# A change to a kernel

A Trainium2 kernel in raw Bass. Each change is traced through the code before it is run; then its result is given, and at the end why.

## The inputs

From the reference program:

~~~python
kernel_name = 'mk_decoder_postln_d2_seqx_r4_4818c7'
~~~

The reference program's inputs, by name, type and shape:

~~~text
x: float32 [32, 128, 256]
ctx_1024: float32 [32, 128, 256]
L0_attn_Wg: float32 [256, 256]
L0_attn_bg: float32 [256]
L0_attn_Wv: float32 [256, 256]
L0_attn_bv: float32 [256]
L0_attn_Wo: float32 [256, 256]
L0_attn_bo: float32 [256]
L0_xattn_Wq: float32 [256, 256]
L0_xattn_bq: float32 [256]
L0_xattn_Wk: float32 [256, 256]
L0_xattn_bk: float32 [256]
L0_xattn_Wv: float32 [256, 256]
L0_xattn_bv: float32 [256]
L0_xattn_Wo: float32 [256, 256]
L0_xattn_bo: float32 [256]
L0_ffn_w_int8: int32 [256, 256]
L0_ffn_weight_scale: float32 []
L0_ffn_bias: float32 [256]
L1_attn_ln_w: float32 [256]
L1_attn_ln_b: float32 [256]
L1_attn_v_w: float32 [512, 256]
L1_attn_v_b: float32 [512]
L1_attn_mx_w: float32 [1152, 256]
L1_attn_mx_b: float32 [1152]
L1_attn_h_w: float32 [256, 512]
L1_attn_h_b: float32 [256]
L1_attn_qk_gamma: float32 [2, 128]
L1_attn_qk_beta: float32 [2, 128]
L1_attn_ema_delta: float32 [256, 16, 1]
L1_attn_ema_alpha: float32 [256, 16, 1]
L1_attn_ema_beta: float32 [256, 16, 1]
L1_attn_ema_gamma: float32 [256, 16]
L1_attn_ema_omega: float32 [256]
L1_attn_rb_alpha: float32 [1, 128]
L1_attn_rb_beta: float32 [1, 128]
L1_xattn_Wq: float32 [1024, 256]
L1_xattn_bq: float32 [1024]
L1_xattn_Wk: float32 [1024, 256]
L1_xattn_bk: float32 [1024]
L1_xattn_Wv: float32 [1024, 256]
L1_xattn_bv: float32 [1024]
L1_xattn_Wo: float32 [256, 1024]
L1_xattn_bo: float32 [256]
L1_ffn_router_w: float32 [8, 256]
L1_ffn_w1: float32 [8, 256, 1024]
L1_ffn_w2: float32 [8, 1024, 256]
~~~

## The kernel

This version passes the check below. Parts that the changes do not touch are left out, as marked.

~~~python
import math
from contextlib import ExitStack
import numpy as np
import concourse.bass as bass
from concourse import mybir
F32 = mybir.dt.float32
BF16 = mybir.dt.bfloat16
I32 = mybir.dt.int32
U32 = mybir.dt.uint32
ALU = mybir.AluOpType
ACT = mybir.ActivationFunctionType
AX = mybir.AxisListType
P = 128
B, S, D = 32, 128, 256
TILES = B * S // P
H = 16
HALF = H // 2
# ... lines 18 to 35 left out
def item_done(eng, sem, n, inc=1):
    eng.wait_ge(sem, (n + 1) * inc)
def slot_free(eng, sem, n, depth, inc=1):
    if type(n) is int and n < depth:
        return
    eng.wait_ge(sem, (n + (1 - depth)) * inc)
# ... lines 42 to 44 left out
    def sb(self, name, shape, dt=F32):
        return self.stack.enter_context(self.nc.sbuf_tensor(f"{self.name}_{name}", shape, dt))
# ... lines 47 to 61 left out
def bcast(row, n=P):
# ... lines 63 to 76 left out
        kit = Kit(nc, stack, "l0a")
# ... lines 78 to 87 left out
        kit = Kit(nc, stack, "l0ap")
# ... lines 89 to 91 left out
        xt = kit.sb("xt", [P, 2, D])
# ... lines 93 to 96 left out
        ps_t = [kit.ps(f"ps_t{u}", [P, D]) for u in range(2)]
        ps_gv = [kit.ps(f"ps_gv{u}", [P, 2 * D]) for u in range(2)]
        w_loaded, b_loaded, made = kit.sem("w_loaded"), kit.sem("b_loaded"), kit.sem("ident_made")
        x_loaded = [kit.sem(f"x_loaded{u}") for u in range(2)]
        xt_ready, xt_copied, gv_ready = kit.sem("xt_ready"), kit.sem("xt_copied"), kit.sem("gv_ready")
# ... lines 102 to 180 left out
        kit = Kit(nc, stack, "l0ah")
        identb = kit.sb("identb", [P, P], BF16)
        ones = kit.sb("ones", [P, P])
        after = kit.sb("after", [P, P])
# ... lines 185 to 206 left out
        neg, half, eps = (kit.sb(n, [P, G]) for n in ("neg", "half", "eps"))
# ... lines 208 to 469 left out
def l0_xattn(nc, x_in, ctx, wq, wk, wv, wo, bq, bk, bv, bo, parity, kv, x_out):
    G = 4
    NG, GP, PAIRS = TILES // G, G * P, H // 2
    with ExitStack() as stack:
        kit = Kit(nc, stack, "l0x")
# ... lines 475 to 501 left out
        neg, half, eps = (kit.sb(n, [P, G]) for n in ("neg", "half", "eps"))
# ... lines 503 to 518 left out
        weights = ((w_q, wq), (w_k, wk), (w_v, wv), (w_o, wo))
# ... lines 520 to 779 left out
L, BM, Z, HV, NE = B, S, 128, 512, 16
BQ = P // L
class GatedAttentionInput:
    G = 4
    def __init__(self, nc, stack, m):
        kit = Kit(nc, stack, "mw")
        self.m, self.kit = m, kit
# ... lines 787 to 797 left out
        self.w_loaded = kit.sem("w_loaded")
# ... lines 799 to 811 left out
    W_LOADS = 16 * 13
# ... lines 813 to 816 left out
class EarlyKeysValues:
    G, W = 2, 64
    NG, GP, C = TILES // G, G * P, H * W // P
    COUNT = 9 * NG
    def __init__(self, nc, stack, ctx, w, k_out, v_out):
        kit = Kit(nc, stack, "kv")
# ... lines 823 to 833 left out
        self.made, self.kept = kit.sem("made"), kit.sem("kept")
        self.k_stored = [kit.sem(f"k_stored{b}") for b in range(2)]
        self.v_stored = [kit.sem(f"v_stored{b}") for b in range(2)]
        self.kit = kit
# ... lines 838 to 892 left out
    def keep(self, act, first, last):
        for n in range(first, last):
# ... lines 895 to 901 left out
            elif kind == "keys":
# ... lines 903 to 906 left out
                for c in range(2):
                    ins = act.activation(self.kt[:, g % 2, 2 * i + c, :], bank[:, c * self.GP:(c + 1) * self.GP], ACT.Identity,
# ... lines 909 to 924 left out
FFN_FIRST, FFN_STEP = 10, 5
CONV_AFTER = 40
def l0_ffn(nc, x_in, w_int, w_scale, bias_row, ln_w, ln_b, kv, x_out, xn_out):
# ... lines 928 to 930 left out
    with ExitStack() as stack:
        kit = Kit(nc, stack, "ffn")
# ... lines 933 to 944 left out
        sums = kit.sb("sums", [P, 2, G])
        st = kit.sb("st", [P, 2, 7, G])
        neg, half = kit.sb("neg", [P, G]), kit.sb("half", [P, G])
        eps = kit.sb("eps", [P, G])
        xs = kit.sb("xs", [P, G, D])
# ... lines 950 to 956 left out
        ps_t = [kit.ps(f"ps_t{u}", [P, 2, G, P], BF16) for u in range(2)]
# ... lines 958 to 973 left out
        with nc.Block() as block:
# ... lines 975 to 1007 left out
            def _(pool):
# ... lines 1009 to 1022 left out
                def then(ins):
                    ins.then_inc(ln_step, 1)
                    count[0] += 1
                    pool.wait_ge(ln_step, count[0])
                def roots(g):
# ... lines 1028 to 1031 left out
                    at = [ln[:, g % 2, i, :] for i in range(8)]
# ... lines 1033 to 1061 left out
            def _(act):
# ... lines 1063 to 1087 left out
                for s in range(1, NG + 2):
                    first = FFN_FIRST + FFN_STEP * (s - 1)
# ... lines 1090 to 1099 left out
            def _(pe):
# ... lines 1101 to 1118 left out
                for s in range(NG):
                    first = FFN_FIRST + FFN_STEP * s
# ... lines 1121 to 1191 left out
def mega_conv(nc, xn, ema, gamma, omega, toep, kv, mw, mx_out):
    G, CH = 4, D // 4
    with ExitStack() as stack:
        kit = Kit(nc, stack, "mc")
# ... lines 1196 to 1209 left out
        xg = kit.sb("xg", [P, BM, CH])
# ... lines 1211 to 1218 left out
        with nc.Block() as block:
# ... lines 1220 to 1244 left out
            def _(pool):
                pool.iota(lag[:, :], pattern=[[1, L]], base=0, channel_multiplier=0,
                          allow_small_or_imprecise_dtypes=True).then_inc(lag_set, 1)
# ... lines 1248 to 1250 left out
            def _(act):
                first = FFN_FIRST + FFN_STEP * TILES // 4
# ... lines 1253 to 1270 left out
            def _(dve):
# ... lines 1272 to 1281 left out
                for h in range(2):
                    ins = dve.tensor_tensor(arg[:, h, :, :], q[:, 2, h, :].unsqueeze(2).to_broadcast([P, NE, L]),
# ... lines 1284 to 1287 left out
                for h in range(2):
                    ins = dve.tensor_tensor(kr[:, h, :, :], ex[:, h, :, :],
# ... lines 1290 to 1298 left out
            def _(pe):
                first = FFN_FIRST + FFN_STEP * TILES // 4
# ... lines 1301 to 1313 left out
def mega_attn(nc, x_in, xn_in, mx_in, kv, mw, x_out):
    G = 4
    NG, GP = TILES // G, G * P
    XT = 3
    with ExitStack() as stack:
        kit = Kit(nc, stack, "ma")
# ... lines 1320 to 1322 left out
        xin, xin_loaded, w_loaded, W_LOADS = mw.xin, mw.xin_loaded, mw.w_loaded, mw.W_LOADS
# ... lines 1324 to 1330 left out
        xt = kit.sb("xt", [P, XT, 4, GP])
# ... lines 1332 to 1347 left out
        half, eps = kit.sb("half", [P, G]), kit.sb("eps", [P, G])
        ps_t = [kit.ps(f"ps_t{i}", [P, 4, P]) for i in range(2)]
# ... lines 1350 to 1369 left out
        with nc.Block() as block:
# ... lines 1371 to 1412 left out
            def _(act):
                def copy_xt(g):
# ... lines 1415 to 1466 left out
            def _(dve):
# ... lines 1468 to 1471 left out
                for i in range(2):
                    ins = dve.tensor_scalar(rr[:, i, 0, :], rot[:, 0, :], ab[:, i, 0:1], None, ALU.mult)
                ins.then_inc(rot_done, 1)
                dve.wait_ge(rot_done, 1)
                for i in range(2):
                    ins = dve.scalar_tensor_tensor(out=rr[:, i, 1, :], in0=rot[:, 1, :], scalar=ab[:, i, 1:2],
# ... lines 1478 to 1480 left out
                for i in range(2):
                    ins = dve.tensor_copy(rt[:, i, :].rearrange("p (l b) -> p l b", b=BQ),
# ... lines 1483 to 1536 left out
                def mix(g):
# ... lines 1538 to 1540 left out
                    dve.tensor_tensor(df[:, :, :], ho[:, :, :], x[:, g % 3, :, :], ALU.subtract).then_inc(diff_done, 1)
# ... lines 1542 to 1559 left out
                def apply(g):
                    item_done(dve, rstd_done, g)
                    slot_free(dve, stored[g % 2], g // 2, 1, 16 * G)
                    for t in range(G):
                        dve.tensor_scalar(y[:, g % 2, t, :], res[:, g % 2, t, :], mv[:, g % 2, t, 0:1], rstd[:, g % 2, t:t + 1],
                                          ALU.subtract, ALU.mult).then_inc(normed, 1)
# ... lines 1566 to 1582 left out
            def _(pe):
                pe.wait_ge(made, 2)
                def transposes(g):
                    for i in range(4):
# ... lines 1587 to 1591 left out
                        else:
                            pe.wait_ge(xt_copied, 4 * g + i - 1)
# ... lines 1594 to 1596 left out
                def project_z(g):
                    pe.wait_ge(xt_copied, 4 * g + 2)
# ... lines 1599 to 1602 left out
                def project_v(g):
                    pe.wait_ge(xt_copied, 4 * g + 4)
# ... lines 1605 to 1657 left out
                def attend(g):
                    item_done(pe, et_copied, g)
                    item_done(pe, v_done, g, G)
                    for t in range(G):
                        if t >= 2:
                            pe.wait_ge(gated, G * g + t - 1)
                        elif g + 1 < NG:
                            pe.wait_ge(xt_copied, 4 * (g + 1) + t + 3)
# ... lines 1666 to 1674 left out
                pe.wait_ge(w_loaded, W_LOADS)
                for g in range(NG + 1):
# ... lines 1677 to 1683 left out
                        project_r(g)
                        project_u(g)
                        transpose_e(g)
                    if g >= 1:
                        project_h(g - 1)
# ... lines 1689 to 1695 stand in the diff
        kit = Kit(nc, stack, "l1x")
        ident = kit.sb("ident", [P, P])
        w_q = kit.sb("w_q", [P, 2, H * W])
        w_o = kit.sb("w_o", [P, C, D])
        b_q, b_v = kit.sb("b_q", [P, C]), kit.sb("b_v", [P, C])
# ... lines 1701 to 1714 left out
        stats = kit.sb("stats", [P, 2, 6])
        mv = kit.sb("mv", [P, 2, G, 2])
        ln = kit.sb("ln", [P, 2, 4, G])
        neg, half, eps = (kit.sb(n, [P, G]) for n in ("neg", "half", "eps"))
        rw = kit.sb("rw", [P, 2, EXPERTS])
# ... lines 1720 to 1727 stand in the diff
        hot = kit.sb("hot", [P, TOPK, G, EXPERTS])
        best, pick = kit.sb("best", [P, TOPK, G]), kit.sb("pick", [P, G])
        gk = kit.sb("gk", [P, 5, G])
        base = kit.sb("base", [P, TOPK, TILES + 1, EXPERTS])
        pos, gg = kit.sb("pos", [P, TOPK, G, EXPERTS]), kit.sb("gg", [P, TOPK, G, EXPERTS])
        kept, sf = kit.sb("kept", [P, TOPK, G]), kit.sb("sf", [P, TOPK, G])
# ... lines 1734 to 1744 stand in the diff
        ps_p = [kit.ps(f"ps_p{i}", [P, 2 * GP]) for i in range(2)]
        names = ("made", "set", "q_loaded", "o_loaded", "bv_spread", "bv_multiplied", "bias_ready", "xct_ready", "xct_copied",
                 "q_projected", "q_biased",
                 "scored", "maxed", "shifted", "exped", "summed", "inverted", "e_scaled", "e_transposed", "et_copied", "applied",
                 "ot_copied", "multiplied", "x_biased", "residual_done", "stats_done", "mv_done", "ln_step", "ln_done", "normed",
                 "r_loaded", "preset", "cut", "y_transposed", "xr_copied", "routed", "lg_copied", "picked", "gate_exped",
                 "counted", "placed", "based", "mapped", "doubled", "numbered")
        (made, set_, q_loaded, o_loaded, bv_spread, bv_multiplied, bias_ready, xct_ready, xct_copied,
# ... lines 1753 to 1755 left out
         r_loaded, preset, cut, y_transposed, xr_copied, routed, lg_copied, picked, gate_exped,
# ... lines 1757 to 1775 left out
        with nc.Block() as block:
            @block.gpsimd
            def _(pool):
                identity_f32(nc, pool, ident, made)
                pool.memset(half[:, :], -0.5).then_inc(set_, 1)
                pool.memset(neg[:, :], -1.0).then_inc(set_, 1)
                pool.memset(eps[:, :], LN_EPS).then_inc(set_, 1)
                pool.memset(ones[:, :], 1.0).then_inc(preset, 1)
                pool.memset(upto[:, :], 1.0).then_inc(preset, 1)
                pool.iota(prio[:, :], pattern=[[-1, EXPERTS]], base=EXPERTS, channel_multiplier=0,
                          allow_small_or_imprecise_dtypes=True).then_inc(preset, 1)
# ... lines 1787 to 1800 stand in the diff
                                   pattern=[[1, EXPERTS], [-1, EXPERTS]], channel_multiplier=0).then_inc(cut, 1)
                pool.wait_ge(set_, 3)
                pool.wait_ge(o_loaded, 3 * 16)
                pool.tensor_copy(b_vs[:, :, :], b_v[:, :].unsqueeze(2).to_broadcast([P, C, P])).then_inc(bv_spread, 1)
                def bias_x(g):
# ... lines 1806 to 1809 left out
                    pool.tensor_tensor(xb[:, g % 2, :, :], x[:, g % 3, :, :], b_all[:, :].unsqueeze(1).to_broadcast([P, G, D]),
# ... lines 1811 to 1815 left out
                def roots(g):
# ... lines 1817 to 1820 left out
                    pool.tensor_tensor(ln[:, g % 2, 0, :], ln[:, g % 2, 2, :], half[:, :], ALU.pow).then_inc(ln_step, 1)
# ... lines 1822 to 1825 left out
                def number_rows(g):
                    if g >= RG:
                        pool.wait_ge(dispatched[g % RG], 16 * TOPK * G * (g // RG))
                    at = G * g % ROW_SLOTS
                    pool.tensor_copy(row[:, at:at + G, :, D + 1], number[:, G * g:G * g + G].unsqueeze(2).to_broadcast([P, G, TOPK])).then_inc(numbered, 1)
                def dispatch(n):
# ... lines 1832 to 1835 left out
                    if n == 0:
                        pool.wait_ge(xs_zeroed, (ZERO_PARTS + GROUP // P) * 16)
                    for k in range(TOPK):
                        pool.indirect_dma_start(xs, bass.IndirectOffsetOnAxis(slot[:, k, n:n + 1], 0),
                                                row[:, n % ROW_SLOTS, k, :], None).then_inc(dispatched[g % RG], 16)
# ... lines 1841 to 1843 left out
            def _(sp):
                def load(g):
                    slot_free(sp, x_biased, g, 3)
                    slot_free(sp, xct_ready, g, 3)
                    sp.dma_start(x[:, g % 3, :, :], rows(x_in, g)).then_inc(x_loaded[g % 3], 16)
                def load_kv(g):
                    slot_free(sp, scored, g, 2, 2 * G)
                    sp.dma_start(kt[:, g % 2, :, :], k_in[g, :, :].rearrange("p (c n) -> p c n", c=C)).then_inc(k_loaded[g % 2], 16)
                    slot_free(sp, applied, g, 2, 2 * G)
                    sp.dma_start(va[:, g % 2, :, :], v_in[g, :, :].rearrange("p (t n) -> p t n", t=G)).then_inc(v_loaded[g % 2], 16)
# ... lines 1854 to 1863 left out
                sp.dma_start(rw[:, :, :], across(router)).then_inc(r_loaded, 16)
                def store(g):
                    item_done(sp, normed, g, G)
                    at = G * g % ROW_SLOTS
                    sp.dma_start(rows(xo, g), row[:, at:at + G, 0, 0:D]).then_inc(xo_stored[g % RG], 16)
                for g in range(2, NG + 5):
# ... lines 1870 to 1873 left out
                    if g == NG:
                        sp.dma_start(w_first[:, :], w12[0, :, :]).then_inc(w_loaded, 16)
                    if g >= 5:
                        store(g - 5)
                for i in range(RG):
                    sp.wait_ge(dispatched[i], 16 * TOPK * G * NG // RG)
                sp.dma_start(xg[:, 0, :, :], xs[0:GROUP, :].rearrange("(q p) d -> p q d", p=P)).then_inc(xg_loaded, 16)
            @block.tensor
            def _(pe):
                pe.wait_ge(made, 2)
# ... lines 1884 to 1899 left out
                def project_q(g, i):
# ... lines 1901 to 1917 left out
                    for c in range(2):
                        at = slice((2 * i + c) * P, (2 * i + c + 1) * P)
# ... lines 1920 to 1922 left out
                def score(n, u):
# ... lines 1924 to 1927 left out
                    for c in range(4):
                        for q in range(2):
                            at = slice(W * q, W * q + W)
# ... lines 1931 to 1939 left out
                def apply(n, u):
# ... lines 1941 to 1945 left out
                    for c in range(4 * u, 4 * u + 4):
                        for q in range(2):
                            at = W * (2 * c + q)
# ... lines 1949 to 1994 left out
            def _(act):
# ... lines 1996 to 1999 left out
                def bias_q(g, i):
# ... lines 2001 to 2004 left out
                    for c in range(2):
                        ins = act.activation(qt[:, g % 2, 2 * i + c, :], ps_p[i % 2][:, c * GP:(c + 1) * GP], ACT.Identity,
                                             bias=b_q[:, 2 * i + c:2 * i + c + 1])
                    ins.then_inc(q_biased, 1)
# ... lines 2009 to 2020 left out
                def normalise(g):
                    item_done(act, ln_done, g)
                    if g >= RG:
                        act.wait_ge(dispatched[g % RG], 16 * TOPK * G * (g // RG))
                        act.wait_ge(xo_stored[g % RG], 16 * (g // RG))
# ... lines 2026 to 2046 left out
            def _(dve):
# ... lines 2048 to 2050 left out
                def shift(n, u):
# ... lines 2052 to 2055 left out
                    dve.tensor_reduce(top[:, u, :], scores, AX.X, ALU.max).then_inc(maxed, 1)
                    item_done(dve, maxed, i)
                    slot_free(dve, exped, i, 2)
                    dve.tensor_tensor(sx[:, u, :, :], scores, spread(top[:, u, :], P), ALU.subtract).then_inc(shifted, 1)
                def sums(n, u):
# ... lines 2061 to 2063 left out
                    dve.tensor_reduce(rs[:, n % 2, u, :], e[:, n % 2, u, :, :], AX.X, ALU.add).then_inc(summed, 1)
# ... lines 2065 to 2087 left out
                def pick_expert(rg, c):
                    def then(ins):
                        ins.then_inc(picked, 1)
                        done[0] += 1
                        dve.wait_ge(picked, done[0])
                    done = [PICK_STEPS * rg + 6 * c]
# ... lines 2094 to 2103 left out
                def place_rows(rg):
# ... lines 2105 to 2108 left out
                    def then(ins):
                        ins.then_inc(placed, 1)
                        done[0] += 1
                        dve.wait_ge(placed, done[0])
                    done = [PLACE_STEPS * rg]
# ... lines 2114 to 2116 left out
                    dve.tensor_tensor(pos[:, :, :, :], inside, base[:, :, n:n + G, :], ALU.add).then_inc(based, 1)
# ... lines 2118 to 2125 left out
                    if rg >= RG:
                        dve.wait_ge(dispatched[rg % RG], 16 * TOPK * G * (rg // RG))
                    at = n % ROW_SLOTS
                    then(dve.tensor_tensor(row[:, at:at + G, :, D].rearrange("p t k -> p k t"), kept[:, :, :], gk[:, 3:5, :], ALU.mult))
                    then(dve.tensor_tensor(gg[:, 0, :, :], pos[:, 0, :, :], base[:, 1, n:n + G, :], ALU.add))
                    then(dve.tensor_tensor(gg[:, 1, :, :], pos[:, 1, :, :], base[:, 0, n + 1:n + G + 1, :], ALU.add))
                    then(dve.tensor_tensor(pos[:, :, :, :].rearrange("p k t e -> p (k t) e"), gg[:, :, :, :].rearrange("p k t e -> p (k t) e"),
                                           region[:, :].unsqueeze(1).to_broadcast([P, TOPK * G, EXPERTS]), ALU.add))
                    then(dve.tensor_tensor(gg[:, :, :, :], pos[:, :, :, :], hot[:, :, :, :], ALU.mult))
                    then(dve.tensor_reduce(sf[:, :, :], gg[:, :, :, :], AX.X, ALU.add))
                    then(dve.tensor_copy(slot[:, :, n:n + G], sf[:, :, :]))
                    assert done[0] == PLACE_STEPS * (rg + 1)
                def map_groups():
                    done = [0]
                    def then(ins):
                        ins.then_inc(mapped, 1)
# ... lines 2142 to 2171 stand in the diff
    with ExitStack() as stack:
        kit = Kit(nc, stack, "me")
        ident = kit.sb("ident", [P, P])
        w = kit.sb("w", [P, WB - 1, W2 + FC * D])
        xt = kit.sb("xt", [P, 2, 2, GROUP])
        h = kit.sb("h", [P, 2, FC, GROUP])
# ... lines 2178 to 2183 stand in the diff
        stats = kit.sb("stats", [P, TILES, 6])
        mv = kit.sb("mv", [P, TILES, 2])
        std = kit.sb("std", [P, TILES])
        rstd = kit.sb("rstd", [P, TILES])
        shift = kit.sb("shift", [P, TILES])
        eps = kit.sb("eps", [P, 1])
# ... lines 2190 to 2202 stand in the diff
            return a.rearrange("(b q p) d -> b p q d", q=Q, p=P)
        def rows(a, b):
            return a[YB * b:YB * b + YB, :, :].rearrange("t p d -> p t d")
        token_rows = xo.rearrange("t p d -> (t p) d")
        with nc.Block() as block:
            @block.gpsimd
            def _(pool):
                identity_f32(nc, pool, ident, made)
# ... lines 2211 to 2243 stand in the diff
                    item_done(sp, normed, b, YB)
                    sp.dma_start(rows(x_out, b), acc[:, YB * b:YB * b + YB, :]).then_inc(stored, 16)
                unrolled(NB, [(0, load_r)])
                unrolled(NB, [(0, store)])
                sp.wait_ge(stored, 16 * NB)
            @block.tensor
            def _(pe):
                pe.wait_ge(made, 2)
# ... lines 2252 to 2258 stand in the diff
                def up(j):
                    item_done(pe, w_loaded[j % WB], j // WB, 16)
                    item_done(pe, xt_copied, j)
                    for i in range(FC // 2):
# ... lines 2263 to 2275 stand in the diff
                        last.then_inc(down, 1)
                unrolled(GROUPS, [(0, transposes), (1, up), (2, down_)])
# ... lines 2278 to 2287 stand in the diff
                    at = slice(YB * b, YB * b + YB)
                    act.wait_ge(mv_done, YB * (b + 1))
                    act.activation(std[:, at], mv[:, at, 1], ACT.Sqrt, bias=eps[:, :]).then_inc(std_done, 1)
                def apply(b):
                    item_done(act, shift_done, b)
                    for t in range(YB):
                        at = slice(YB * b + t, YB * b + t + 1)
                        act.activation(acc[:, YB * b + t, :], r[:, b, t, :], ACT.Identity, scale=rstd[:, at], bias=shift[:, at]).then_inc(normed, 1)
                unrolled(NB, [(0, root), (0, apply)])
            @block.vector
            def _(dve):
# ... lines 2299 to 2321 stand in the diff
                    item_done(dve, stats_done, t)
                    dve.bn_aggr(mv[:, t, :], stats[:, t, :]).then_inc(mv_done, 1)
                def invert(b):
                    at = slice(YB * b, YB * b + YB)
                    item_done(dve, std_done, b)
                    dve.reciprocal(rstd[:, at], std[:, at]).then_inc(rstd_done, 1)
                    item_done(dve, rstd_done, b)
                    dve.scalar_tensor_tensor(out=shift[:, at], in0=mv[:, at, 0], scalar=-1.0, in1=rstd[:, at],
                                             op0=ALU.mult, op1=ALU.mult).then_inc(shift_done, 1)
                unrolled(TILES, [(0, moments), (YB + 1, lambda t: invert(t // YB) if t % YB == 0 else None)])
        kit.clear_semaphores()
def unrolled(count, steps):
    for s in range(count + max(lag for lag, _ in steps)):
        for lag, f in steps:
# ... lines 2336 to 2344 stand in the diff
ROW_SLOTS = 8
GROUPS_AHEAD = 6
PICK_STEPS, HOTS_DONE, PLACE_STEPS = 12, 11, 14
REGION = MAX_GROUPS * GROUP
def l1_tail(nc, x_in, k_in, v_in, w, router, w12, xs, xs_zeroed, xo, xo_stored, x_out):
    with ExitStack() as stack:
# ... lines 2351 to 2360 stand in the diff
def decoder_stages(nc, t, out, kit):
    xs = nc.dram_tensor("xs", (SLOTS, ROW), F32, kind="Internal").ap()
    xo = nc.dram_tensor("xo", (TILES + GROUP // P, P, D), F32, kind="Internal").ap()
    xs_zeroed, xo_stored = kit.sem("xs_zeroed"), [kit.sem(f"xo_stored{i}") for i in range(ROW_SLOTS // 2)]
    x1, x2, x3, x4 = (nc.dram_tensor(f"x{n}", (TILES, P, D), F32, kind="Internal").ap() for n in range(1, 5))
    l0_attn(nc, t["x"], t["wgv"], t["bgv"], t["wo0"], t["bo0"], x1, xs, xo, kit.sb("zero", [P, ROW]), xs_zeroed)
# ... lines 2367 to 2379 left out
def kernel(**inputs):
# ... lines 2381 to 2397 left out
    half = Z // 2
# ... lines 2399 to 2429 left out
~~~

## The check

Each version is built for the chip and then run in the instruction-level simulator with its race detector on. The run must end, and the outputs must be finite and agree with the reference within bounds. A version can fail by a data race, a semaphore race, a deadlock, NaN or inf, wrong values, a read of memory that it has not written, or a refusal by the build. The simulator fills memory that was never written with NaN and refuses most reads of bytes that still belong to an earlier tile.

## Change 1, to the kernel above

~~~diff
--- before.py
+++ after.py
@@ -1689,7 +1689,7 @@
                     if g < NG:
                         attend(g)
         kit.clear_semaphores()
-def l1_xattn(nc, x_in, k_in, v_in, w, router, w12, xs, xs_zeroed, w_first, xg, w_loaded, xg_loaded, expert, place, xo, xo_stored):
+def l1_xattn(nc, x_in, k_in, v_in, w, router, w12, xs, xs_zeroed, w_first, xg, w_loaded, xg_loaded, expert, place, split, extra, xo, xo_stored):
     G, W = 2, 64
     NG, GP, C = TILES // G, G * P, H * W // P
     with ExitStack() as stack:
@@ -1720,8 +1720,8 @@
         ones, upto = kit.sb("ones", [P, P]), kit.sb("upto", [P, P])
         prio, region = kit.sb("prio", [P, EXPERTS]), kit.sb("region", [P, EXPERTS])
         through = kit.sb("through", [P, EXPERTS, EXPERTS])
-        levels = kit.sb("levels", [P, EXPERTS, MAX_GROUPS])
-        index = kit.sb("index", [P, GROUPS, EXPERTS])
+        levels = kit.sb("levels", [P, 2, EXPERTS, MAX_GROUPS])
+        index = kit.sb("index", [P, PAIRS + EXTRA, EXPERTS])
         xr = kit.sb("xr", [P, G, 2, P])
         lg = kit.sb("lg", [P, 2, G, EXPERTS])
         eq, big = kit.sb("eq", [P, G, EXPERTS]), kit.sb("big", [P, G, EXPERTS])
@@ -1734,11 +1734,12 @@
         slot = kit.sb("slot", [P, TOPK, TILES], U32)
         row = kit.sb("row", [P, ROW_SLOTS, TOPK, ROW])
         number = kit.sb("number", [P, TILES])
-        cnt, grp, end = (kit.sb(n, [P, EXPERTS]) for n in ("cnt", "grp", "end"))
-        sums_ = kit.sb("sums", [P, EXPERTS, EXPERTS])
-        over = kit.sb("over", [P, EXPERTS, MAX_GROUPS])
-        ended = kit.sb("ended", [P, GROUPS, EXPERTS])
-        at_, past, spot = (kit.sb(n, [P, GROUPS]) for n in ("at", "past", "spot"))
+        cnt = kit.sb("cnt", [P, EXPERTS])
+        sums_ = kit.sb("sums", [P, 2, EXPERTS, EXPERTS])
+        over = kit.sb("over", [P, 2, EXPERTS, MAX_GROUPS])
+        grp = kit.sb("grp", [P, 2, EXPERTS])
+        ended = kit.sb("ended", [P, PAIRS + EXTRA, EXPERTS])
+        at_, past, spot = (kit.sb(n, [P, PAIRS + EXTRA]) for n in ("at", "past", "spot"))
         ps_s = kit.ps("ps_s", [P, 2, 4, P])
         ps_e = [kit.ps(f"ps_e{i}", [P, 4, P]) for i in range(2)]
         ps_o = kit.ps("ps_o", [P, C, P])
@@ -1787,14 +1788,15 @@
                 pool.iota(region[:, :], pattern=[[REGION, EXPERTS]], base=-1, channel_multiplier=0,
                           allow_small_or_imprecise_dtypes=True).then_inc(preset, 1)
                 pool.memset(through[:, :, :], 1.0).then_inc(preset, 1)
-                pool.iota(levels[:, :, :], pattern=[[0, EXPERTS], [GROUP, MAX_GROUPS]], base=0, channel_multiplier=0,
-                          allow_small_or_imprecise_dtypes=True).then_inc(preset, 1)
-                pool.iota(index[:, :, :], pattern=[[1, GROUPS], [0, EXPERTS]], base=0, channel_multiplier=0,
+                for half_too in range(2):
+                    pool.iota(levels[:, half_too, :, :], pattern=[[0, EXPERTS], [GROUP, MAX_GROUPS]], base=0 if half_too else P,
+                              channel_multiplier=0, allow_small_or_imprecise_dtypes=True).then_inc(preset, 1)
+                pool.iota(index[:, :, :], pattern=[[1, PAIRS + EXTRA], [0, EXPERTS]], base=0, channel_multiplier=0,
                           allow_small_or_imprecise_dtypes=True).then_inc(preset, 1)
                 pool.iota(number[:, :], pattern=[[P, TILES]], base=1, channel_multiplier=1,
                           allow_small_or_imprecise_dtypes=True).then_inc(preset, 1)
-                pool.wait_ge(preset, 8)
-                pool.memset(levels[:, :, 0:1], -1.0).then_inc(cut, 1)
+                pool.wait_ge(preset, 9)
+                pool.memset(levels[:, :, 0, 0:1], -1.0).then_inc(cut, 1)
                 pool.affine_select(out=upto[:, :], in_=upto[:, :], compare_op=ALU.is_ge, fill=0.0, base=0,
                                    pattern=[[1, P]], channel_multiplier=-1).then_inc(cut, 1)
                 pool.affine_select(out=through[:, :, :], in_=through[:, :, :], compare_op=ALU.is_ge, fill=0.0, base=0,
@@ -2142,30 +2144,36 @@
                         done[0] += 1
                         dve.wait_ge(mapped, done[0])
                     def over_groups(a):
-                        return a.unsqueeze(1).to_broadcast([P, GROUPS, EXPERTS])
+                        return a.unsqueeze(1).to_broadcast([P, PAIRS + EXTRA, EXPERTS])
                     then(dve.tensor_tensor(cnt[:, :], base[:, 0, TILES, :], base[:, 1, TILES, :], ALU.add))
-                    then(dve.tensor_tensor(over[:, :, :], cnt[:, :].unsqueeze(2).to_broadcast([P, EXPERTS, MAX_GROUPS]),
-                                           levels[:, :, :], ALU.is_gt))
-                    then(dve.tensor_reduce(grp[:, :], over[:, :, :], AX.X, ALU.add))
-                    then(dve.tensor_tensor(sums_[:, :, :], grp[:, :].unsqueeze(1).to_broadcast([P, EXPERTS, EXPERTS]),
-                                           through[:, :, :], ALU.mult))
-                    then(dve.tensor_reduce(end[:, :], sums_[:, :, :], AX.X, ALU.add))
-                    then(dve.tensor_tensor(ended[:, :, :], index[:, :, :], over_groups(end[:, :]), ALU.is_ge))
+                    for half_too in range(2):
+                        then(dve.tensor_tensor(over[:, half_too, :, :], cnt[:, :].unsqueeze(2).to_broadcast([P, EXPERTS, MAX_GROUPS]),
+                                               levels[:, half_too, :, :], ALU.is_gt))
+                    then(dve.tensor_reduce(grp[:, :, :], over[:, :, :, :], AX.X, ALU.add))
+                    dve.tensor_copy(split[:, 0, :], grp[:, 0, :])
+                    then(dve.tensor_tensor(split[:, 1, :], grp[:, 1, :], grp[:, 0, :], ALU.subtract))
+                    for single in range(2):
+                        then(dve.tensor_tensor(sums_[:, single, :, :], split[:, single, :].unsqueeze(1).to_broadcast([P, EXPERTS, EXPERTS]),
+                                               through[:, :, :], ALU.mult))
+                    then(dve.tensor_reduce(split[:, 2:4, :], sums_[:, :, :, :], AX.X, ALU.add))
+                    then(dve.tensor_tensor(ended[:, :, :], index[:, :, :], over_groups(split[:, 2, :]), ALU.is_ge))
                     then(dve.tensor_reduce(at_[:, :], ended[:, :, :], AX.X, ALU.add))
-                    then(dve.tensor_scalar(expert[:, :], at_[:, :], float(EXPERTS - 1), None, ALU.min))
-                    then(dve.tensor_tensor(ended[:, :, :], ended[:, :, :], over_groups(grp[:, :]), ALU.mult))
+                    dve.tensor_scalar(expert[:, :], at_[:, 0:PAIRS], float(EXPERTS - 1), None, ALU.min)
+                    dve.tensor_scalar(extra[:, 0, :], at_[:, PAIRS:], float(EXPERTS - 1), None, ALU.min)
+                    then(dve.tensor_tensor(ended[:, :, :], ended[:, :, :], over_groups(split[:, 0, :]), ALU.mult))
                     then(dve.tensor_reduce(past[:, :], ended[:, :, :], AX.X, ALU.add))
                     then(dve.scalar_tensor_tensor(out=spot[:, :], in0=at_[:, :], scalar=float(MAX_GROUPS), in1=past[:, :],
                                                   op0=ALU.mult, op1=ALU.subtract))
                     then(dve.tensor_tensor(past[:, :], spot[:, :], index[:, :, 0], ALU.add))
-                    then(dve.tensor_scalar(place[:, :], past[:, :], float(PLACES), None, ALU.min))
+                    dve.tensor_scalar(place[:, :], past[:, 0:PAIRS], float(PLACES), None, ALU.min)
+                    then(dve.tensor_scalar(extra[:, 1, :], past[:, PAIRS:], float(PLACES), None, ALU.min))
                 walk([(0, lambda n: shift(n, 0)), (2, residual), (0, lambda n: sums(n, 0)), (0, lambda n: shift(n, 1)), (6, lambda n: place_rows(n // G)), (0, lambda n: sums(n, 1))],
                      [(0, lambda n: shift(n, 0)), (0, lambda n: sums(n, 0)), (2, residual), (0, lambda n: shift(n, 1)), (5, lambda n: take_logits(n // G)), (5, lambda n: pick_expert(n // G, 0)), (0, lambda n: sums(n, 1)), (5, lambda n: pick_expert(n // G, 1))])
                 map_groups()
         kit.clear_semaphores()
 EXPERTS, FFN, TOPK = 8, 1024, 2
 CAPACITY = max(1, int(1.25 * (B * S) / EXPERTS * TOPK))
-def moe_experts(nc, w12, w_first, xg, w_first_loaded, xg_first_loaded, expert, place, xs, xo, xo_stored, x_out):
+def moe_experts(nc, w12, w_first, xg, w_first_loaded, xg_first_loaded, expert, place, split, extra, xs, xo, xo_stored, x_out):
     FC, Q, WB, XB, HB, YB = FFN // P, GROUP // P, 6, GROUPS_AHEAD, 4, 4
     NB = TILES // YB
     W2 = 2 * FFN
@@ -2178,6 +2186,14 @@
         yo = kit.sb("yo", [P, 2, Q, D])
         spare = kit.sb("spare", [P, Q])
         acc = kit.sb("acc", [P, TILES, D])
+        back = kit.sb("back", [P, SINGLES, EXPERTS])
+        units, order = kit.sb("units", [P, EXPERTS]), kit.sb("order", [P, EXPERTS])
+        half = kit.sb("half", [P, EXTRA, 2])
+        begun, site = kit.sb("begun", [P, EXPERTS]), kit.sb("site", [P, EXPERTS])
+        own, own2 = kit.sb("own", [P, SINGLES, EXPERTS]), kit.sb("own2", [P, SINGLES, EXPERTS])
+        found = kit.sb("found", [P, 4, SINGLES])
+        other = kit.sb("other", [P, 2, EXTRA, 2])
+        lone = kit.sb("lone", [P, 2, SINGLES], I32)
         pad = kit.sb("pad", [P, 2, Q])
         row = kit.sb("row", [P, 2, Q], U32)
         r = kit.sb("r", [P, NB, YB, D])
@@ -2190,13 +2206,18 @@
         ps_t = [kit.ps(f"ps_t{i}", [P, 2, GROUP]) for i in range(2)]
         ps_h = [kit.ps(f"ps_h{i}", [P, 2, GROUP]) for i in range(HB)]
         ps_y = [kit.ps(f"ps_y{i}", [P, 2 * D]) for i in range(Q)]
-        names = ("made", "eps_set", "spare_set", "transposed", "xt_copied", "hidden", "gelued", "down", "y_gated", "padded", "row_ready",
+        names = ("made", "eps_set", "spare_set", "transposed", "xt_copied", "hidden", "gelued", "down", "y_gated", "padded", "row_ready", "singled", "consts",
                  "added", "stats_done", "mv_done", "std_done", "rstd_done", "shift_done", "normed", "stored")
-        (made, eps_set, spare_set, transposed, xt_copied, hidden, gelued, down, y_gated, padded, row_ready,
+        (made, eps_set, spare_set, transposed, xt_copied, hidden, gelued, down, y_gated, padded, row_ready, singled, consts,
          added, stats_done, mv_done, std_done, rstd_done, shift_done, normed, stored) = (kit.sem(n) for n in names)
         w_loaded = [w_first_loaded] + [kit.sem(f"w_loaded{i}") for i in range(1, WB)]
         xg_loaded = [xg_first_loaded] + [kit.sem(f"xg_loaded{i}") for i in range(1, XB)]
         r_loaded = [kit.sem(f"r_loaded{i}") for i in range(NB)]
+        SINGLE_STEPS = 13
+        def size(j):
+            return Q if j < PAIRS else 1
+        def first(j):
+            return Q * j if j < PAIRS else Q * PAIRS + j - PAIRS
         def weights(j):
             return w[:, j % WB - 1, :] if j % WB else w_first[:, :]
         def blocks(a):
@@ -2211,33 +2232,54 @@
                 pool.memset(eps[:, :], LN_EPS).then_inc(eps_set, 1)
                 pool.iota(spare[:, :], pattern=[[P, Q]], base=B * S + 1, channel_multiplier=1,
                           allow_small_or_imprecise_dtypes=True).then_inc(spare_set, 1)
+                pool.iota(back[:, :, :], pattern=[[-1, SINGLES], [0, EXPERTS]], base=SINGLES - 1, channel_multiplier=0,
+                          allow_small_or_imprecise_dtypes=True).then_inc(consts, 1)
+                pool.iota(units[:, :], pattern=[[Q * MAX_GROUPS, EXPERTS]], base=0, channel_multiplier=0,
+                          allow_small_or_imprecise_dtypes=True).then_inc(consts, 1)
+                pool.iota(order[:, :], pattern=[[1, EXPERTS]], base=0, channel_multiplier=0,
+                          allow_small_or_imprecise_dtypes=True).then_inc(consts, 1)
+                pool.iota(half[:, :, :], pattern=[[0, EXTRA], [1, 2]], base=0, channel_multiplier=0,
+                          allow_small_or_imprecise_dtypes=True).then_inc(consts, 1)
                 for sem in xo_stored:
                     pool.wait_ge(sem, 16 * TILES // 2 // len(xo_stored))
                 def add(j):
                     item_done(pool, row_ready, j)
-                    slot_free(pool, added, j, 1, 16 * Q)
-                    for q in range(Q):
-                        item_done(pool, y_gated, Q * j + q)
+                    if j >= 1:
+                        pool.wait_ge(added, 16 * first(j))
+                    for q in range(size(j)):
+                        item_done(pool, y_gated, first(j) + q)
                         pool.indirect_dma_start(token_rows, bass.IndirectOffsetOnAxis(row[:, j % 2, q:q + 1], 0),
                                                 yo[:, j % 2, q, :], None, compute_op=ALU.add).then_inc(added, 16)
                 unrolled(GROUPS, [(0, add)])
             @block.sync
             def _(sp):
                 def load_w(j):
-                    slot_free(sp, down, j, WB, Q)
-                    e = sp.value_load(expert[0:1, j:j + 1], min_val=0, max_val=EXPERTS - 1)
+                    if j >= WB:
+                        sp.wait_ge(down, first(j - WB + 1))
+                    if j < PAIRS:
+                        e = sp.value_load(expert[0:1, j:j + 1], min_val=0, max_val=EXPERTS - 1)
+                    else:
+                        e = sp.value_load(lone[0:1, 0, j - PAIRS:j - PAIRS + 1], min_val=0, max_val=EXPERTS - 1)
                     sp.dma_start(weights(j), w12[bass.ds(e, 1), :, :].rearrange("e p n -> (e p) n")).then_inc(w_loaded[j % WB], 16)
                 def load_x(j):
                     slot_free(sp, transposed, j, XB)
-                    slot_free(sp, y_gated, j, XB, Q)
                     slot_free(sp, row_ready, j, XB)
-                    b = sp.value_load(place[0:1, j:j + 1], min_val=0, max_val=PLACES)
-                    sp.dma_start(xg[:, j % XB, :, :], blocks(xs)[bass.ds(b, 1), :, :, :].rearrange("b p q d -> (b p) q d")
-                                 ).then_inc(xg_loaded[j % XB], 16)
+                    if j >= XB:
+                        sp.wait_ge(y_gated, first(j - XB + 1))
+                    if j < PAIRS:
+                        b = sp.value_load(place[0:1, j:j + 1], min_val=0, max_val=PLACES)
+                        sp.dma_start(xg[:, j % XB, :, :], blocks(xs)[bass.ds(b, 1), :, :, :].rearrange("b p q d -> (b p) q d")
+                                     ).then_inc(xg_loaded[j % XB], 16)
+                    else:
+                        b = sp.value_load(lone[0:1, 1, j - PAIRS:j - PAIRS + 1], min_val=0, max_val=Q * PLACES + 1)
+                        sp.dma_start(xg[:, j % XB, 0, :], xs.rearrange("(b p) d -> b p d", p=P)[bass.ds(b, 1), :, :].rearrange("b p d -> (b p) d")
+                                     ).then_inc(xg_loaded[j % XB], 16)
                 for j in range(1, GROUPS):
+                    if j == PAIRS:
+                        sp.wait_ge(singled, SINGLE_STEPS)
                     load_x(j)
                     load_w(j)
-                sp.wait_ge(added, 16 * Q * GROUPS)
+                sp.wait_ge(added, 16 * first(GROUPS))
                 def load_r(b):
                     sp.dma_start(r[:, b, :, :], rows(xo, b)).then_inc(r_loaded[b], 16)
                 def store(b):
@@ -2252,7 +2294,7 @@
                 def transposes(j):
                     item_done(pe, xg_loaded[j % XB], j // XB, 16)
                     slot_free(pe, xt_copied, j, 2)
-                    for q in range(Q):
+                    for q in range(size(j)):
                         for c in range(2):
                             last = pe.transpose(ps_t[j % 2][:, c, q * P:(q + 1) * P], xg[:, j % XB, q, c * P:(c + 1) * P], ident[:, :])
                     last.then_inc(transposed, 1)
@@ -2263,13 +2305,14 @@
                         slot_free(pe, gelued, FC // 2 * j + i, HB)
                         for f in (2 * i, 2 * i + 1):
                             for c in range(2):
-                                last = pe.matmul(ps_h[i % HB][:, f % 2, :], weights(j)[:, FFN * c + f * P:FFN * c + f * P + P],
-                                                 xt[:, j % 2, c, :], start=c == 0, stop=c == 1)
+                                last = pe.matmul(ps_h[i % HB][:, f % 2, 0:P * size(j)], weights(j)[:, FFN * c + f * P:FFN * c + f * P + P],
+                                                 xt[:, j % 2, c, 0:P * size(j)], start=c == 0, stop=c == 1)
                         last.then_inc(hidden, 1)
                 def down_(j):
                     pe.wait_ge(gelued, FC // 2 * (j + 1))
-                    for q in range(Q):
-                        slot_free(pe, y_gated, Q * j + q, Q)
+                    for q in range(size(j)):
+                        if j >= 1:
+                            pe.wait_ge(y_gated, first(j - 1) + min(q + 1, size(j - 1)))
                         for f in range(FC):
                             last = pe.matmul(ps_y[q][:, 0:D], h[:, j % 2, f, q * P:(q + 1) * P],
                                              weights(j)[:, W2 + D * f:W2 + D * f + D], start=f == 0, stop=f == FC - 1)
@@ -2278,10 +2321,11 @@
             @block.scalar
             def _(act):
                 def gelu(j):
-                    slot_free(act, down, j, 2, Q)
+                    if j >= 2:
+                        act.wait_ge(down, first(j - 1))
                     for i in range(FC // 2):
                         item_done(act, hidden, FC // 2 * j + i)
-                        act.activation(h[:, j % 2, 2 * i:2 * i + 2, :], ps_h[i % HB][:, :, :], ACT.Gelu).then_inc(gelued, 1)
+                        act.activation(h[:, j % 2, 2 * i:2 * i + 2, 0:P * size(j)], ps_h[i % HB][:, :, 0:P * size(j)], ACT.Gelu).then_inc(gelued, 1)
                 unrolled(GROUPS, [(0, gelu)])
                 act.wait_ge(eps_set, 1)
                 def root(b):
@@ -2299,23 +2343,53 @@
                 def copy_xt(j):
                     item_done(dve, transposed, j)
                     slot_free(dve, hidden, j, 2, FC // 2)
-                    dve.tensor_copy(xt[:, j % 2, :, :], ps_t[j % 2][:, :, :]).then_inc(xt_copied, 1)
+                    dve.tensor_copy(xt[:, j % 2, :, 0:P * size(j)], ps_t[j % 2][:, :, 0:P * size(j)]).then_inc(xt_copied, 1)
                 def rows_of(j):
                     item_done(dve, xg_loaded[j % XB], j // XB, 16)
                     slot_free(dve, row_ready, j, 2)
-                    dve.scalar_tensor_tensor(out=pad[:, j % 2, :], in0=xg[:, j % XB, :, D + 1], scalar=0.0, in1=spare[:, :],
+                    tokens, n = xg[:, j % XB, 0:size(j), D + 1], size(j)
+                    dve.scalar_tensor_tensor(out=pad[:, j % 2, 0:n], in0=tokens, scalar=0.0, in1=spare[:, 0:n],
                                              op0=ALU.is_equal, op1=ALU.mult).then_inc(padded, 1)
                     item_done(dve, padded, j)
-                    slot_free(dve, added, j, 2, 16 * Q)
-                    dve.scalar_tensor_tensor(out=row[:, j % 2, :], in0=xg[:, j % XB, :, D + 1], scalar=-1.0, in1=pad[:, j % 2, :],
+                    if j >= 2:
+                        dve.wait_ge(added, 16 * first(j - 1))
+                    dve.scalar_tensor_tensor(out=row[:, j % 2, 0:n], in0=tokens, scalar=-1.0, in1=pad[:, j % 2, 0:n],
                                              op0=ALU.add, op1=ALU.add).then_inc(row_ready, 1)
                 def gate_y(j):
-                    slot_free(dve, added, j, 2, 16 * Q)
-                    for q in range(Q):
-                        item_done(dve, down, Q * j + q)
+                    if j >= 2:
+                        dve.wait_ge(added, 16 * first(j - 1))
+                    for q in range(size(j)):
+                        item_done(dve, down, first(j) + q)
                         dve.tensor_scalar(yo[:, j % 2, q, :], ps_y[q][:, 0:D], xg[:, j % XB, q, D:D + 1], None, ALU.mult).then_inc(y_gated, 1)
+                def map_singles():
+                    done = [0]
+                    def then(ins):
+                        ins.then_inc(singled, 1)
+                        done[0] += 1
+                        dve.wait_ge(singled, done[0])
+                    def each(a):
+                        return a.unsqueeze(1).to_broadcast([P, SINGLES, EXPERTS])
+                    dve.wait_ge(consts, 4)
+                    dve.scalar_tensor_tensor(out=site[:, :], in0=split[:, 0, :], scalar=float(Q), in1=units[:, :], op0=ALU.mult, op1=ALU.add)
+                    then(dve.tensor_tensor(begun[:, :], split[:, 3, :], split[:, 1, :], ALU.subtract))
+                    then(dve.tensor_tensor(own[:, :, :], back[:, :, :], each(begun[:, :]), ALU.is_ge))
+                    then(dve.tensor_tensor(own2[:, :, :], back[:, :, :], each(split[:, 3, :]), ALU.is_lt))
+                    then(dve.tensor_tensor(own[:, :, :], own[:, :, :], own2[:, :, :], ALU.mult))
+                    then(dve.tensor_reduce(found[:, 0, :], own[:, :, :], AX.X, ALU.add))
+                    then(dve.tensor_tensor(own2[:, :, :], own[:, :, :], each(order[:, :]), ALU.mult))
+                    then(dve.tensor_reduce(found[:, 1, :], own2[:, :, :], AX.X, ALU.add))
+                    then(dve.tensor_tensor(own2[:, :, :], own[:, :, :], each(site[:, :]), ALU.mult))
+                    then(dve.tensor_reduce(found[:, 2, :], own2[:, :, :], AX.X, ALU.add))
+                    then(dve.tensor_scalar(found[:, 3, :], found[:, 0, :], -1.0, 1.0, ALU.mult, ALU.add))
+                    dve.tensor_tensor(other[:, 0, :, :], extra[:, 0, :].unsqueeze(2).to_broadcast([P, EXTRA, 2]),
+                                      found[:, 3, :].rearrange("p (a b) -> p a b", b=2), ALU.mult)
+                    then(dve.scalar_tensor_tensor(out=other[:, 1, :, :], in0=extra[:, 1, :].unsqueeze(2).to_broadcast([P, EXTRA, 2]),
+                                                  scalar=float(Q), in1=half[:, :, :], op0=ALU.mult, op1=ALU.add))
+                    then(dve.tensor_tensor(other[:, 1, :, :], other[:, 1, :, :], found[:, 3, :].rearrange("p (a b) -> p a b", b=2), ALU.mult))
+                    then(dve.tensor_tensor(lone[:, :, :], other[:, :, :, :].rearrange("p k a b -> p k (a b)"), found[:, 1:3, :], ALU.add))
+                    assert done[0] == SINGLE_STEPS
                 dve.wait_ge(spare_set, 1)
-                unrolled(GROUPS, [(0, copy_xt), (2, rows_of), (2, gate_y)])
+                unrolled(GROUPS, [(0, copy_xt), (2, rows_of), (2, gate_y), (3, lambda j: map_singles() if j == 0 else None)])
                 def moments(t):
                     item_done(dve, r_loaded[t // YB], 0, 16)
                     dve.bn_stats(stats[:, t, :], r[:, t // YB, t % YB, :]).then_inc(stats_done, 1)
@@ -2336,9 +2410,11 @@
             if 0 <= s - lag < count:
                 f(s - lag)
 GROUP = 256
-GROUPS = (TOPK * B * S - EXPERTS) // GROUP + EXPERTS
+SINGLES, EXTRA = EXPERTS, EXPERTS // 2
+PAIRS = TOPK * B * S // GROUP
+GROUPS = PAIRS + SINGLES
 MAX_GROUPS = B * S // GROUP
-PLACES = EXPERTS * MAX_GROUPS + GROUPS - TOPK * B * S // GROUP - 1
+PLACES = EXPERTS * MAX_GROUPS + EXTRA
 SLOTS = (PLACES + 1) * GROUP
 ZERO_PARTS = 32
 ROW = D + 2
@@ -2351,10 +2427,11 @@
         kit = Kit(nc, stack, "moe")
         w_first = kit.sb("w_first", [P, 2 * FFN + FFN // P * D])
         xg = kit.sb("xg", [P, GROUPS_AHEAD, GROUP // P, ROW])
-        expert, place = (kit.sb(n, [P, GROUPS], I32) for n in ("expert", "place"))
+        expert, place = (kit.sb(n, [P, PAIRS], I32) for n in ("expert", "place"))
+        split, extra = kit.sb("split", [P, 4, EXPERTS]), kit.sb("extra", [P, 2, EXTRA])
         w_loaded, xg_loaded = kit.sem("w_first_loaded"), kit.sem("xg_first_loaded")
-        l1_xattn(nc, x_in, k_in, v_in, w, router, w12, xs, xs_zeroed, w_first, xg, w_loaded, xg_loaded, expert, place, xo, xo_stored)
-        moe_experts(nc, w12, w_first, xg, w_loaded, xg_loaded, expert, place, xs, xo, xo_stored, x_out)
+        l1_xattn(nc, x_in, k_in, v_in, w, router, w12, xs, xs_zeroed, w_first, xg, w_loaded, xg_loaded, expert, place, split, extra, xo, xo_stored)
+        moe_experts(nc, w12, w_first, xg, w_loaded, xg_loaded, expert, place, split, extra, xs, xo, xo_stored, x_out)
 def decoder(nc, t, out):
     with ExitStack() as stack:
         decoder_stages(nc, t, out, Kit(nc, stack, "dec"))
~~~

### Trace

**Step 1: inventory, in diff order.**
- `l1_xattn` gains `split` and `extra`. `levels`, `over`, `grp`, `sums_` gain a dim of 2; `index`, `ended`, `at_`, `past`, `spot` take PAIRS + EXTRA; `end` goes.
- Pool setup: two `levels` iotas, `preset` waited at 9, the -1 memset over `levels[:, :, 0, 0:1]`.
- `map_groups`: pair counts, single counts, cumulative sums, `expert`, `place`, `extra`.
- `moe_experts`: eleven small SBUF tensors, semaphores `singled` and `consts`, helpers `size` and `first`.
- Pool: four iotas; `add` waits through `first`. SP: `load_w`, `load_x` read `lone` for j >= 32; final wait on `added`.
- PE, ACT, DVE: slices `0:P * size(j)`, waits through `first`, new `map_singles`.
- Constants: PAIRS, SINGLES, EXTRA, GROUPS, PLACES, SLOTS. `l1_tail` allocates and passes `split`, `extra`.

**Step 2: constants.** PAIRS = 2*4096/256 = 32, SINGLES = 8, EXTRA = 4, GROUPS = 40 (was 39), MAX_GROUPS = 16, PLACES = 132 (was 134), SLOTS = 133*256 = 34048. `first`: first(31) = 62, first(32) = 64, first(33) = 65, first(40) = 72. The globals are defined before the kernel is called. The `PAIRS` in `l0_xattn` is local.

**Step 3: do 32 pairs and 8 singles hold every row?** With `base=P` the first half counts levels 128 + 256m below cnt; the second counts 256m. For cnt = 300 the results are 1 and 2: one pair, one single. For cnt = 400 they are 2 and 2: two pairs. Expert 0 is forced to one pair by the -1 in both halves, matching the preloaded `xs[0:GROUP]`. Pairs total at most floor((8192 + 8*127)/256) = 35, so extras are at most 3, within EXTRA. In 128-row units the total is at most 71; a forced pair at cnt_0 in 1..128 makes 72, and cnt_0 = 0 gives 70 + 2 = 72. Capacity is 64 + 8 = 72. Once pairs reach 32, two slots per extra plus the singles fit in 8. Below 32 pairs, singles are at most 8, one per expert. Capacity suffices.

**Step 4: `preset` and `cut`.** Increments are ones, upto, prio, region, through, two levels, index, number: 9, equal to `pool.wait_ge(preset, 9)`. The memset's shape is [P, 2, 1]. Waits on `preset` by other engines, if there are any, are left out. A remaining wait for 8 would still cover everything through `index`; only `number` comes ninth, and Pool itself reads that in `number_rows`.

**Step 5: `map_groups`, unsignalled instructions.** `dve.tensor_copy(split[:, 0, :], grp[:, 0, :])` carries no increment. Can `sums_` read `split[:, 0]` early? The next DVE instruction writes `split[:, 1]` and is waited for by `then`. The Trainium skill (PSUM page) calls the VectorE queue strict FIFO, and its VectorE page has the next op start after the pipe empties, so the copy precedes the signalled one. `expert` plus `extra[:, 0]` before `ended`, and `place` before `extra[:, 1]`, have the same form; none of these feeds its immediate successor. Every real input was produced behind a `then`. Shapes: the reduce [P,2,8,16] goes to [P,2,8], and [P,2,8,8] goes to `split[:, 2:4, :]`, [P,2,8]. No early read arises.

**Step 6: places.** Pair j of expert e gets 16e - start_e + j, with `past` weighted by `split[:, 0]`. An idle pair has at_ = 8, giving 128 - T + j. T is at least 28, so an idle j = 35 gives 135, clamped to 132. Blocks 128 to 132 exist (SLOTS = 133*256). The zeroing of `xs` is in left-out lines; its total `(ZERO_PARTS + GROUP // P) * 16` is unchanged, and whether its slicing suits 34048 rows cannot be seen.

**Step 7: `map_singles` arithmetic.** Increments: begun 1, own 2, own2 3, product 4, found0 5, own2 6, found1 7, own2 8, found2 9, found3 10, other1 11, other1 scaled 12, lone 13. That equals SINGLE_STEPS = 13. Slot s belongs to a single when 7 - s lies in [begun, end), so singles fill from slot 7 down while extras take 2a and 2a+1 from 0 up; step 3 keeps them apart. `site` = 32e + 2*pairs_e is the 128-row block after the pairs. An idle slot has found3 = 1 and block at most 2*132 + 1 = 265, equal to `max_val=Q * PLACES + 1`; `xs` has 266 such blocks. `lone` is I32 written from small exact floats. `other[:, 0]` is unsignalled but precedes the signalled `other[:, 1]`, and is first read two waits later. `split` and `extra` were written by DVE in the previous block.

**Step 8: constants for `map_singles`.** Pool issues four iotas with `consts` before its waits on `xo_stored`, and DVE waits for 4. `units`, `back`, `order`, `half` are all covered.

**Step 9: can SP and DVE block each other?** SP waits `singled` 13 at j = 32, after load_w(31). DVE runs `map_singles` at s = 3, after gate_y(1), which needs only groups 0 to 3 loaded. SP loads those before any reuse wait. No cycle.

**Step 10: `load_w` and `load_x`.** At j = 6, `down` >= first(1) = 2; at j = 39, first(34) = 66, so group 33 is finished, the last user of slot 3. `load_x` waits `transposed`, `row_ready` and `y_gated` for j - 6, which are the three readers of `xg`. A single writes `xg[:, j % XB, 0, :]` as [128, 258], and readers use q = 0 only. Each load still adds 16, matching `j // XB`.

**Step 11: PE and ACT at the boundary.** `down_(32)`, q = 0 waits `y_gated` >= 62 + 1 = 63, so `ps_y[0]` of group 31 has been read. `down_(33)` waits 65; `down_(39)` waits first(38) + 1 = 71. For pairs, 2(j-1) + q + 1 equals the old threshold. `gelu(33)` waits `down` >= first(32) = 64, so group 31's `h` slot is released. `gelu(34)` waits 65, group 32 done. `hidden` and `gelued` still count 4 per group. Singles write and read columns 0:128 on both sides, so no stale half is read. The start flags clear only bits of an already finished neighbour in `ps_h`, whose data stays.

**Step 12: `added`.** Pool waits 16*first(j) before group j, so all earlier scatters have landed. `rows_of(j)` and `gate_y(j)` wait 16*first(j-1), covering group j-2. Could increments of two in-flight scatters meet that threshold early? Group j-1 is issued only once `added` has reached it, so no. The end is 16*72 = 1152, two per pair and one per single. Spare rows reach 4096 + 255, inside `xo`'s 34 tiles.

**Step 13: operands and space.** `tokens` is [P, n] and matches `spare[:, 0:n]` and `pad`. The main tensors of the MoE stage are w 81920, w_first 16384, xg 12384, xt 4096, h 16384, yo 4096, acc and r 65536, ident 512, zero 1032: 202344 bytes. The named small ones, new included, add about 3 KB, leaving roughly 7 KB under 208 KiB. Growth in `l1_xattn` is about 1.1 KB, and its total cannot be formed.

**Step 14: forecast.** No printed line yields a fault. The riskiest new access is SP's `value_load` of `lone` followed by the dynamic load, closed by `sp.wait_ge(singled, SINGLE_STEPS)` with a count of exactly 13. What remains open is the unseen zeroing of `xs` under the new SLOTS and the unseen space total. The version is expected to pass.

Verdict before the run: it passes the check (chance of passing: 83 in 100).

### Result

The version failed with a data race.

~~~text
RaceCondition: Single-core race (core 0)
WRITE(me_back) without proper synchronization with prior op READ(l1x_row) that updates dec_xo_stored1 to 64, but this WRITE only waited on dec_xo_stored1 >= 48. The prior op is SDMA packets on HWDGE queue of SP (qSPDynamicHW) engines 0,1,2,3,4,5,6,7,8,9,10,11,12,13,14,15 (#459 on engine 0).
Prior Instruction I-17633 :  SP DMACopy wait:S[l1x_normed]>=28 out=[dt.float32@xo_set+851968:[[256, 128], [32768, 2], [1, 256]]] in=[dt.float32@l1x_row_set+1032:[[4128, 128], [516, 2], [1, 256]]] queue=qSPDynamicHW mode=Copy oob_is_err=True cce_op=AluOpType.bypass single_packet=False ant_dge_precooked=True  update:S[dec_xo_stored1]+=16
Current Instruction I-24145 :  PL Iota out=[dt.float32@me_back_set:[[64, 128], [1, 64]]] pattern=[[-1, 8], [0, 8]] base=7 channel_multiplier=0  update:S[me_consts]++1
~~~

## Why change 1 failed

Another version passed the same check. Against the failing version:

~~~diff
--- before.py
+++ after.py
@@ -2232,6 +2232,8 @@
                 pool.memset(eps[:, :], LN_EPS).then_inc(eps_set, 1)
                 pool.iota(spare[:, :], pattern=[[P, Q]], base=B * S + 1, channel_multiplier=1,
                           allow_small_or_imprecise_dtypes=True).then_inc(spare_set, 1)
+                for sem in xo_stored:
+                    pool.wait_ge(sem, 16 * TILES // 2 // len(xo_stored))
                 pool.iota(back[:, :, :], pattern=[[-1, SINGLES], [0, EXPERTS]], base=SINGLES - 1, channel_multiplier=0,
                           allow_small_or_imprecise_dtypes=True).then_inc(consts, 1)
                 pool.iota(units[:, :], pattern=[[Q * MAX_GROUPS, EXPERTS]], base=0, channel_multiplier=0,
@@ -2240,8 +2242,6 @@
                           allow_small_or_imprecise_dtypes=True).then_inc(consts, 1)
                 pool.iota(half[:, :, :], pattern=[[0, EXTRA], [1, 2]], base=0, channel_multiplier=0,
                           allow_small_or_imprecise_dtypes=True).then_inc(consts, 1)
-                for sem in xo_stored:
-                    pool.wait_ge(sem, 16 * TILES // 2 // len(xo_stored))
                 def add(j):
                     item_done(pool, row_ready, j)
                     if j >= 1:
~~~

`l1_tail` runs `l1_xattn`, then `moe_experts`. Leaving the first stage frees `l1x_row`, and the message shows `me_back` written over bytes that SP's stores still read.

The prior op is `store(13)`. Its wait is `normed` 2*14 = 28, its output offset 851968 = 26*32768 is tile 26, and its source offset 1032 = 2*516 is row slot 2. It raises `xo_stored[1]` from 48 to 64. `normalise(13)` waited only for 16*3 = 48. SP's closing waits cover `dispatched`, not `xo_stored`. The full wait, 16*32//2//4 = 64, is Pool's loop `for sem in xo_stored:`, and the change put the `back` iota ahead of it.

The repair moves that loop above the four iotas. This is a cure: all stores have landed before Pool writes `back`. DVE's `map_singles` writes are then ordered too, through `dve.wait_ge(consts, 4)`. The kernel before the change had the same loop, with the writes of `ident`, `eps` and `spare` ahead of it but not these four iotas.

The rule comes from the message, and the DMA page agrees: only the full semaphore count shows that a DMA has finished. A chip could be harmed, because a late store would copy iota values into `xo`. How often that would happen is not run.

The trace in hindsight. Step 8 went wrong. It recorded that "Pool issues four iotas with `consts` before its waits on `xo_stored`" and then asked only whether DVE waits for all four. It assumed that the new tensors' bytes were free once `l1_xattn` had ended.

The printed code shows otherwise. `row` belongs to the `l1x` stack, `store` reads it by DMA, and SP's last printed waits in that stage are on `dispatched`. The only printed waits for 64 on `xo_stored` are the loop that the iotas precede. Step 13 added up sizes but never asked whose bytes the new tensors reuse. Step 14 then ranked `lone` as the riskiest access.

Step 5 reached an acceptable result partly for a wrong reason. The VectorE page says the DRAIN does not make a same-engine read-after-write safe. What helps here is the semaphore wait.

Step 3 left the forced pair out of one bound. With `cnt_0` at most 128, the other seven experts can need 35 pairs and expert 0 adds one, so there can be 36 pairs and 4 extras, not 3. That still fits EXTRA = 4 and plays no part in this failure.

To carry over. When a change adds early writes to tensors of a stage that reuses an earlier stage's SBUF, find every DMA that may still read or write the freed tensors. Check that each new write comes where each such DMA is known to be complete, for example behind a wait for its full count.
